# A change to a kernel

A Trainium2 kernel in raw Bass for eight cores. Each change is traced through the code before it is run; then its result is given, and at the end why.

## The inputs

From the reference program:

~~~python
kernel_name = 'mk_recurrent_d1_jaxref_2048_e7dc9e'
def setup_inputs(seed: int = 0):
    np.random.seed(seed)
    _w = jnp.asarray
    def _L0_attn_setup():
        import jax, jax.numpy as jnp
        import numpy as np
        import math
        DIM = 2048
        NUM_HEADS = 32
        HEAD_DIM = DIM // NUM_HEADS
        SEQ_LEN = 2048
        BATCH = 2
        ROPE_BASE = 10000.0
        def apply_rope(inputs, positions):
            head_dim = inputs.shape[-1]
            fraction = 2.0 * jnp.arange(head_dim // 2, dtype=inputs.dtype) / head_dim
            timescale = ROPE_BASE ** fraction
            sinusoid = positions[:, None] / timescale[None, None, :]
            sinusoid = sinusoid[..., None]
            sin = jnp.sin(sinusoid)
            cos = jnp.cos(sinusoid)
            first, second = jnp.split(inputs, 2, axis=-1)
            return jnp.concatenate([first * cos - second * sin, second * cos + first * sin], axis=-1)
        key = jax.random.key(seed)
        ks = jax.random.split(key, 9)
        s = 0.02
        inp = {'x': jax.random.normal(ks[0], (BATCH, SEQ_LEN, DIM), dtype=jnp.float32), 'wq_w': jax.random.normal(ks[1], (DIM, DIM), dtype=jnp.float32) * s, 'wq_b': jnp.zeros((DIM,), dtype=jnp.float32), 'wk_w': jax.random.normal(ks[2], (DIM, DIM), dtype=jnp.float32) * s, 'wk_b': jnp.zeros((DIM,), dtype=jnp.float32), 'wv_w': jax.random.normal(ks[3], (DIM, DIM), dtype=jnp.float32) * s, 'wv_b': jnp.zeros((DIM,), dtype=jnp.float32), 'wo_w': jax.random.normal(ks[4], (DIM, DIM), dtype=jnp.float32) * s, 'wo_b': jnp.zeros((DIM,), dtype=jnp.float32)}
        return inp
    _L0_attn_in = _L0_attn_setup()
    def _L0_ffn_setup():
        import jax, jax.numpy as jnp
        import numpy as np
        EPS = 1e-08
        def _quantize(w):
            gamma = jnp.mean(jnp.abs(w))
            return jnp.clip(jnp.round(w / (gamma + EPS)), -1.0, 1.0)
        def _bitlinear(x, w):
            return jnp.matmul(x, _quantize(w).T)
        key = jax.random.key(seed)
        k1, k2, k3, k4 = jax.random.split(key, 4)
        d, h = (2048, 5632)
        x = jax.random.normal(k1, (4, 2048, d), dtype=jnp.float32)
        w1 = jax.random.normal(k2, (h, d), dtype=jnp.float32)
        w2 = jax.random.normal(k3, (h, d), dtype=jnp.float32)
        w3 = jax.random.normal(k4, (d, h), dtype=jnp.float32)
        return {'x': x, 'w1': w1, 'w2': w2, 'w3': w3}
    _L0_ffn_in = _L0_ffn_setup()
    _d = {
        "L0_attn_x": _L0_attn_in["x"],
        "L0_attn_wq_w": _L0_attn_in["wq_w"],
        "L0_attn_wq_b": _L0_attn_in["wq_b"],
        "L0_attn_wk_w": _L0_attn_in["wk_w"],
        "L0_attn_wk_b": _L0_attn_in["wk_b"],
        "L0_attn_wv_w": _L0_attn_in["wv_w"],
        "L0_attn_wv_b": _L0_attn_in["wv_b"],
        "L0_attn_wo_w": _L0_attn_in["wo_w"],
        "L0_attn_wo_b": _L0_attn_in["wo_b"],
        "L0_ffn_w1": _L0_ffn_in["w1"],
        "L0_ffn_w2": _L0_ffn_in["w2"],
        "L0_ffn_w3": _L0_ffn_in["w3"],
    }
    _x0 = _d["L0_attn_x"]
    _d["L0_attn_x"] = jax.random.normal(jax.random.fold_in(jax.random.key(seed), 1), (8, 2048, 2048), dtype=_x0.dtype)
    del _x0
    return _d
~~~

## The kernel

This version passes the check below. Parts that the changes do not touch are left out, as marked.

~~~python
import contextlib
import math
import numpy as np
import ml_dtypes
import concourse.bass as bass
import concourse.mybir as mybir
from concourse.bass_utils import run_bass_kernel_spmd
F32 = mybir.dt.float32
BF16 = mybir.dt.bfloat16
AF = mybir.ActivationFunctionType
ALU = mybir.AluOpType
AX = mybir.AxisListType
class Cfg:
    def __init__(self, L=2048, NH=32, H=5632):
        self.L = L
        self.NH = NH
        self.HD = 64
        self.D = NH * self.HD
        self.H = H
        self.LT = L // 128
        self.DT = self.D // 128
        self.HT = H // 128
        self.OC = self.D // 512
        self.QB = L // 512
def build_nc(cfg: Cfg):
    L, D, H, NH = cfg.L, cfg.D, cfg.H, cfg.NH
    LT, DT, HT, OC, QB = cfg.LT, cfg.DT, cfg.HT, cfg.OC, cfg.QB
    NPR = NH // 2
    NSG = NPR // 4
    HH = HT // 2
    nc = bass.Bass("TRN2", target_bir_lowering=False, detect_race_conditions=False)
    es = contextlib.ExitStack()
    x_in = nc.dram_tensor("x", [L, D], F32, kind="ExternalInput")
    wqk = nc.dram_tensor("wqk", [NPR * 128, DT * 256], F32, kind="ExternalInput")
    wv = nc.dram_tensor("wv", [OC * 128, DT * 512], F32, kind="ExternalInput")
    wo = nc.dram_tensor("wo", [OC * 128, DT * 512], F32, kind="ExternalInput")
    w1 = nc.dram_tensor("w1", [H, D], F32, kind="ExternalInput")
    w2 = nc.dram_tensor("w2", [H, D], F32, kind="ExternalInput")
    w3 = nc.dram_tensor("w3", [H, D], F32, kind="ExternalInput")
    bqk_c = nc.dram_tensor("bqk", [128, 2 * NPR], F32, kind="ExternalInput")
    bv_c = nc.dram_tensor("bv", [1, D], F32, kind="ExternalInput")
    bo_c = nc.dram_tensor("bo", [1, D], F32, kind="ExternalInput")
    tab_c = nc.dram_tensor("tab_c", [NPR * 128, 2 * L], BF16, kind="ExternalInput")
    cst_c = nc.dram_tensor("cst_c", [128, 320], BF16, kind="ExternalInput")
    sel_c = nc.dram_tensor("sel_c", [128, 2], F32, kind="ExternalInput")
    out_t = nc.dram_tensor("out", [L, D], F32, kind="ExternalOutput")
    ctx_sc = nc.dram_tensor("ctx_sc", [D, L], BF16, kind="Internal")
    s_sc = nc.dram_tensor("s_sc", [L, D], BF16, kind="Internal")
    hid_sc = nc.dram_tensor("hid_sc", [LT * 128, HT * 128], BF16, kind="Internal")
    def SEM(n):
        return es.enter_context(nc.semaphore(n))
    TOP = nc.sbuf_top
    X_SZ = DT * L * 2
    V_SZ = 4 * LT * 192 * 2
    O_XNT = (TOP - (X_SZ + 2 * V_SZ + 94208)) // 64 * 64
    O_V0 = O_XNT + X_SZ
    O_V1 = O_V0 + V_SZ
    O_WQK = O_V1 + V_SZ
    O_WV = O_WQK + 16384
    O_QK = O_WV + 16384
    O_ROPE = O_QK + 16384
    O_TAB = O_ROPE + 12288
    O_EXP = O_TAB + 8192
    O_CS = O_EXP + 6144
    O_R = O_CS + 4096
    O_CTX = O_R + 2048
    O_GAM = O_CTX + 4096
    assert O_GAM + 8192 <= TOP
    nc.sbuf_top = O_XNT
    def SB(n, sh, dt):
        return es.enter_context(nc.sbuf_tensor(n, sh, dt))
    def AT(n, sh, dt, off):
        return nc.alloc_sbuf_tensor_at(n, sh, dt, offset=off)
    cst = SB("cst", [128, 320], BF16)
    ones_f = SB("ones_f", [128, 128], F32)
# ... lines 76 to 79 left out
    sel, gs, thv, nthv, epsb = small[:, 0:2], small[:, 2:5], small[:, 5:8], small[:, 8:11], small[:, 11:12]
# ... lines 81 to 86 left out
    XNT = AT("XNT", [128, DT * L], BF16, O_XNT)
    V = [AT("V0", [128, 4 * LT * 192], BF16, O_V0), AT("V1", [128, 4 * LT * 192], BF16, O_V1)]
# ... lines 89 to 98 left out
    tab = AT("tab", [128, 2 * L], BF16, O_TAB)
    expb = [AT(f"expb{i}", [128, 1024], BF16, O_EXP + 2048 * i) for i in range(3)]
    cs = AT("cs", [128, 1024], F32, O_CS)
    rr = AT("rr", [128, 512], F32, O_R)
    ctxo = [AT(f"ctxo{i}", [128, 512], BF16, O_CTX + 1024 * i) for i in range(QB)]
    gch = [AT(f"gch{i}", [128, 1024], F32, O_GAM + 4096 * i) for i in range(2)]
    wos = [AT("wo0", [128, DT * 512], BF16, O_WV), AT("wo1", [128, DT * 512], BF16, O_V0)]
    pc_at = [O_WQK, O_WQK + 4096, O_V0 + 16384, O_V0 + 20480, O_WQK + 8192, O_WQK + 12288, O_TAB, O_TAB + 4096,
             O_ROPE, O_ROPE + 4096, O_ROPE + 8192, O_GAM, O_GAM + 4096, O_QK, O_QK + 4096]
    piece = [AT(f"piece{i}", [128, L], BF16, pc_at[i]) for i in range(NPR - 1)]
    bob = AT("bob", [128, D], BF16, O_V1)
    stile = [AT(f"stile{i}", [128, 512], BF16, O_V1 + 4096 + 1024 * i) for i in range(4)]
    stg = [AT(f"stg{i}", [128, DT * 128], F32, O_V1 + (8192, 16384, 0)[i]) for i in range(3)]
    wb = [AT(f"wb{i}", [128, DT * 128], BF16, (O_QK + 8192, O_QK + 12288, O_EXP, O_CS)[i]) for i in range(4)]
    sgb = [AT("sgb0", [128, 512], F32, O_EXP + 4096), AT("sgb1", [128, 512], F32, O_R)]
    hidb = [AT(f"hidb{i}", [128, 512], BF16, O_CTX + 1024 * i) for i in range(4)]
    w3s = [AT(f"w3s{i}", [128, 512], F32, O_GAM + 2048 * i) for i in range(2)]
    g3 = [AT(f"g3_{i}", [128, D], F32, O_WV + 8192 * i) for i in range(2)]
    w3a_at = ([O_V0 + 2048 * i for i in range(12)] + [O_WQK + 2048 * i for i in range(8)]
              + [O_QK + 2048 * i for i in range(4)] + [O_ROPE + 2048 * i for i in range(6)]
              + [O_TAB + 2048 * i for i in range(4)] + [O_GAM + 4096 + 2048 * i for i in range(2)]
              + [O_WV + 2048 * i for i in range(8)])
    w3a = [AT(f"w3a{i}", [128, 1024], BF16, w3a_at[i]) for i in range(HT)]
    w3b_at = ([O_XNT + 2048 * i for i in range(32)] + [O_QK + 8192 + 2048 * i for i in range(4)]
              + [O_EXP, O_EXP + 2048, O_CS, O_CS + 2048, O_CTX, O_CTX + 2048, O_EXP + 4096, O_R])
    w3b = [AT(f"w3b{i}", [128, 1024], BF16, w3b_at[i]) for i in range(HT)]
    hch = [AT(f"hch{i}", [128, HH * 128], BF16, O_V1 + 5632 * i) for i in range(3)]
    xob = AT("xob", [128, 1024], F32, O_V1 + 16896)
    sob = AT("sob", [128, 1024], BF16, O_V1 + 20992)
    with contextlib.ExitStack() as ps_a:
        sc = [ps_a.enter_context(nc.psum_tensor(f"sc{i}", [128, 1024], F32)) for i in range(2)]
        psc = ps_a.enter_context(nc.psum_tensor("psc", [128, 1024], F32))
        R = [ps_a.enter_context(nc.psum_tensor(f"ring{i}", [128, 512], F32)) for i in range(2)]
    with contextlib.ExitStack() as ps_b:
        pstr = [ps_b.enter_context(nc.psum_tensor(f"pstr{i}", [128, 1024], BF16)) for i in range(4)]
    with contextlib.ExitStack() as ps_c:
        px1 = [ps_c.enter_context(nc.psum_tensor(f"px1_{i}", [128, 512], F32)) for i in range(4)]
        px2 = [ps_c.enter_context(nc.psum_tensor(f"px2_{i}", [128, 512], F32)) for i in range(4)]
    with contextlib.ExitStack() as ps_d:
        po = [ps_d.enter_context(nc.psum_tensor(f"po{i}", [128, 1024], F32)) for i in range(4)]
# ... lines 139 to 141 left out
    d_wqk = [SEM("d_wqk0"), SEM("d_wqk1")]
    d_wv, d_bv = SEM("d_wv"), SEM("d_bv")
    d_sw = [SEM("d_swap0"), SEM("d_swap1")]
    d_g = [SEM("d_gamma0"), SEM("d_gamma1")]
    d_ctx = [SEM(f"d_ctx_st{i}") for i in range(QB)]
    d_wo = [SEM("d_wo0"), SEM("d_wo1")]
    d_bo = SEM("d_bo")
    d_pc = SEM("d_pieces")
    d_st = [SEM(f"d_s_st{i}") for i in range(4)]
    d_stg = [SEM(f"d_stg{i}") for i in range(3)]
    d_g3 = [SEM("d_g3_0"), SEM("d_g3_1")]
    d_w3s = [SEM("d_w3s0"), SEM("d_w3s1")]
    d_w3p = [SEM("d_w3p0"), SEM("d_w3p1")]
    d_hst = [SEM(f"d_hid_st{i}") for i in range(4)]
    d_hch = [SEM(f"d_hch{i}") for i in range(3)]
    d_xob, d_sob, d_out = SEM("d_xob"), SEM("d_sob"), SEM("d_out")
    v_ms, g_ms = SEM("v_memsets"), SEM("g_memsets")
    v_st, a_sd, v_rs, v_xc = SEM("v_stats"), SEM("a_std"), SEM("v_rstd"), SEM("v_centred")
    p_tr, a_xnt = SEM("p_transposed"), SEM("a_xnt")
    p_it = SEM("p_item")
    a_qk, v_ro, g_sq = SEM("a_qk_evicted"), SEM("v_rope"), SEM("g_square")
    v_v, v_nr, v_nx, a_ln, v_sel = SEM("v_v"), SEM("v_norm"), SEM("v_normmax"), SEM("a_lognorm"), SEM("v_sel")
    a_m, v_neg = SEM("a_bound"), SEM("v_bound")
    p_sc, a_ex, v_mk, p_av = SEM("p_scores"), SEM("a_exp"), SEM("v_masked"), SEM("p_context")
    v_cs, a_r, v_cx = SEM("v_ctx_copied"), SEM("a_reciprocal"), SEM("v_ctx")
    v_gr, v_gs, p_th, v_th = SEM("v_gamma"), SEM("v_gamma_sum"), SEM("p_threshold"), SEM("v_threshold")
    v_o = SEM("v_oproj")
    p_f1, p_f2 = SEM("p_x1"), SEM("p_x2")
    v_q, v_g3, v_q3 = SEM("v_w12_ternary"), SEM("v_w3_gamma"), SEM("v_w3_ternary")
    a_sg, v_hd = SEM("a_sigmoid"), SEM("v_hidden")
    p_hc, a_g, v_sg, v_ou = SEM("p_down"), SEM("a_silu"), SEM("v_gated"), SEM("v_out")
    STEPS = [(p, qb, kt) for p in range(NPR) for qb in range(QB) for kt in range(4 * qb + 4)]
    NT = len(STEPS)
    SPP = NT // NPR
    NB = NPR * QB
    MK = [0]
    for (p, qb, kt) in STEPS:
        MK.append(MK[-1] + (1 if kt >= 4 * qb else 0))
    BLK_END = {t: p * QB + qb for t, (p, qb, kt) in enumerate(STEPS) if kt == 4 * qb + 3}
    NMM = {"q": DT, "k": DT, "v": DT, "o": DT, "n": 2, "m": 1, "g": 1}
    ITEMS, BANK, PREV = [], [], []
    user = [-1, -1]
    longs = [0]
    def new_item(kind, a, b):
        if NMM[kind] == DT:
            bank = longs[0] % 2
            longs[0] += 1
        else:
            bank = longs[0] % 2
        ITEMS.append((kind, a, b))
        BANK.append(bank)
        PREV.append(user[bank])
        user[bank] = len(ITEMS) - 1
        return len(ITEMS) - 1
    STARTUP = []
    def startup_item(kind, a, b):
        STARTUP.append((kind, a, b, new_item(kind, a, b)))
    for lb in range(4):
        for j in range(4):
            lt = 4 * lb + j
            STARTUP.append(("t", lt, 0, 0))
            if lt >= 4:
                startup_item("v", 0, lt - 4)
        startup_item("q", 0, lb)
        startup_item("k", 0, lb)
    startup_item("v", 0, 12)
    startup_item("n", 0, 0)
    startup_item("v", 0, 13)
    startup_item("n", 0, 1)
    startup_item("v", 0, 14)
    startup_item("v", 0, 15)
    startup_item("n", 0, 2)
    startup_item("n", 0, 3)
    startup_item("m", 0, 0)
    CHUNK = [[] for _ in range(NT)]
    ENDS = [[] for _ in range(NT + 9)]
    def place(item, m, t):
        if CHUNK[t] and CHUNK[t][-1][0] == item:
            CHUNK[t][-1] = (item, CHUNK[t][-1][1], m + 1)
        else:
            CHUNK[t].append((item, m, m + 1))
        if m + 1 == NMM[ITEMS[item][0]]:
            ENDS[t].append(item)
    def fill(base, seq, inside, steps):
        tot = DT * len(seq) + sum(NMM[i[0]] for i in inside.values())
        k = 0
# ... lines 228 to 237 left out
    for p in range(NPR - 1):
        P = p + 1
# ... lines 240 to 256 left out
    O_IN = 10
# ... lines 258 to 262 left out
    NIT = len(ITEMS)
    IDX = {s: i for i, s in enumerate(ITEMS)}
    ended = [s[3] for s in STARTUP if s[0] != "t"] + [i for ends in ENDS for i in ends] + list(range(
        IDX[("o", 0, O_IN)] if O_IN < LT else IDX[("o", 1, 0)], NIT))
    FIN = {item: i + 1 for i, item in enumerate(ended)}
    assert len(ended) == NIT and len(FIN) == NIT
    QKH = {}
    ORD = {}
    cnt = {"qk": 0, "v": 0, "n": 0, "m": 0, "g": 0, "o": 0}
    for item in ended:
        kind, a, b = ITEMS[item]
# ... lines 274 to 276 left out
        if kind in "qk":
            QKH[4 * a + 2 * (b // 2) + (kind == "k")] = cnt[c]
    ROPE_AT = [[] for _ in range(NT)]
    SQ_AT = [[] for _ in range(NT)]
# ... lines 281 to 285 left out
    SEL_AT = [-1] * NT
    for p in range(1, NPR):
        SEL_AT[(p - 1) * SPP + 37] = p
    NG1 = 2 * HT
    NG = 2 * NG1
    GSTEPS = (NPR - 2) * SPP + 20
    def g_upto(t):
        return min(t, GSTEPS) * NG // GSTEPS
    NW = 2 * HT
    NU = HT * 4
    NP = HT * 4
    NN = 2 * LT
    NK = 2 * NN
    U3 = 4 * (HH + 1)
    def p3_upto(u):
        return max(0, u - U3) * 2 * HT // (NU - U3)
    def gamma_src(j):
        jj = j % NG1
        return (w1, w2)[j // NG1].ap()[(jj // 2) * 128:(jj // 2) * 128 + 128, (jj % 2) * 1024:(jj % 2) * 1024 + 1024]
    def w3_piece(j):
        half, ht, q = j // (2 * HT), (j // 2) % HT, j % 2
        return ht, half * 1024 + q * 512, (w3a, w3b)[half][ht][:, q * 512:(q + 1) * 512]
    def out_slice(n, t):
        return t.ap()[(n % LT) * 128:(n % LT) * 128 + 128, (n // LT) * 1024:(n // LT) * 1024 + 1024]
    def sp_program(e):
        def swap(h):
            s = h % 2
            e.wait_ge(a_qk, QKH[h])
            if h >= 2:
                e.wait_ge(v_ro, 3 * (h - 1))
            for q in range(4):
                e.dma_start(out=qs[s][q * 32:q * 32 + 32, :],
                            in_=qe[s][(q ^ 1) * 32:(q ^ 1) * 32 + 32, :]).then_inc(d_sw[s], 16)
        def tab_load(p):
            if p >= 1:
                e.wait_ge(v_ro, 12 * p)
            e.dma_start(out=tab[:, :], in_=tab_c.ap()[p * 128:(p + 1) * 128, :]).then_inc(d_tab, 16)
        def gamma_load(j):
            if j >= 2:
                e.wait_ge(v_gr, j - 1)
            e.dma_start(out=gch[j % 2][:, :], in_=gamma_src(j)).then_inc(d_g[j % 2], 16)
        def ctx_store(b):
            p, qb = b // QB, b % QB
            e.wait_ge(v_cx, 2 * (b + 1))
            e.dma_start(out=ctx_sc.ap()[p * 128:(p + 1) * 128, qb * 512:(qb + 1) * 512],
                        in_=ctxo[qb][:, :]).then_inc(d_ctx[qb], 16)
        def piece_load(i):
            for qb in range(QB):
                e.wait_ge(d_ctx[qb], 16 * (i + 1))
            e.dma_start(out=piece[i][:, :], in_=ctx_sc.ap()[i * 128:(i + 1) * 128, :]).then_inc(d_pc, 16)
        def s_store(u):
            oc, lt = u // LT, u % LT
            e.wait_ge(v_o, u + 1)
            e.dma_start(out=s_sc.ap()[lt * 128:(lt + 1) * 128, oc * 512:(oc + 1) * 512],
                        in_=stile[u % 4][:, :]).then_inc(d_st[u % 4], 16)
        def w12_load(i):
            if i >= 3:
                e.wait_ge(v_q, 2 * (i - 2))
            e.dma_start(out=stg[i % 3][:, :],
                        in_=(w1, w2)[i % 2].ap()[(i // 2) * 128:(i // 2) * 128 + 128, :]).then_inc(d_stg[i % 3], 16)
        def g3_load(j):
            if j >= 2:
                e.wait_ge(v_g3, j - 1)
            e.dma_start(out=g3[j % 2][:, :], in_=w3.ap()[j * 128:(j + 1) * 128, :]).then_inc(d_g3[j % 2], 16)
        def w3_load(j):
            ht, c0, _ = w3_piece(j)
            if j >= 2:
                e.wait_ge(v_q3, 2 * (j - 1))
            e.dma_start(out=w3s[j % 2][:, :],
                        in_=w3.ap()[ht * 128:(ht + 1) * 128, c0:c0 + 512]).then_inc(d_w3s[j % 2], 16)
        def hid_load(k):
            lt, half = (k // 2) % LT, k % 2
            e.wait_ge(d_hst[lt // 4], 16 * (HH if k == 0 else HT))
            if k < 3:
                e.wait_ge(v_q, 2 * NW)
            else:
                e.wait_ge(p_hc, k - 2)
            e.dma_start(out=hch[k % 3][:, :],
                        in_=hid_sc.ap()[lt * 128:(lt + 1) * 128,
                                        half * HH * 128:(half + 1) * HH * 128]).then_inc(d_hch[k % 3], 16)
        e.dma_start(out=cst[:, :], in_=cst_c.ap()).then_inc(d_cst, 16)
        e.dma_start(out=bqk[:, :], in_=bqk_c.ap()).then_inc(d_bqk, 16)
        e.dma_start(out=sel[:, :], in_=sel_c.ap()).then_inc(d_sel, 16)
        for lt in range(LT):
            if lt >= 3:
                e.wait_ge(v_xc, lt - 2)
            e.dma_start(out=xs[lt % 3][:, :], in_=x_in.ap()[lt * 128:(lt + 1) * 128, :]).then_inc(d_x[lt % 3], 16)
            if lt == 8:
                tab_load(0)
# ... lines 375 to 382 left out
        for t in range(NT + 6):
            if t < NT:
# ... lines 385 to 394 left out
                if t == (NPR - 2) * SPP + 2:
                    e.wait_ge(p_av, 2 * SPP * 12)
                    e.wait_ge(p_it, FIN[IDX[("k", NPR - 2, 3)]])
                    for i in range(4):
                        piece_load(i)
# ... lines 400 to 403 left out
                if t == (NPR - 2) * SPP + 31:
                    e.wait_ge(p_it, FIN[IDX[("k", NPR - 1, 3)]])
                    piece_load(4)
                    piece_load(5)
                if t == (NPR - 2) * SPP + 36:
                    e.wait_ge(v_ro, 12 * NPR)
                    e.wait_ge(p_it, FIN[IDX[("n", NPR - 1, 3)]])
                    for i in range(6, 11):
                        piece_load(i)
# ... lines 413 to 453 left out
    def act_program(e):
        def evict_qk(item):
            kind, p, lb = ITEMS[item]
            h = 4 * p + 2 * (lb // 2) + (kind == "k")
            c = 2 * p + (kind == "k")
            e.wait_ge(p_it, FIN[item])
            if h >= 2:
                e.wait_ge(v_ro, 3 * (h - 1))
            e.activation(qe[h % 2][:, (lb % 2) * 512:(lb % 2) * 512 + 512], R[BANK[item]][:, :], AF.Identity,
                         bias=bqk[:, c:c + 1]).then_inc(a_qk, 1)
        def log_norm(p):
            e.wait_ge(v_nx, 2 * (p + 1))
            if p >= 1:
                e.wait_ge(v_sel, p)
            e.activation(lnx[:, :], nx[:, 1:2], AF.Ln).then_inc(a_ln, 1)
        def bound(item):
            p = ITEMS[item][1]
            e.wait_ge(p_it, FIN[item])
            if p >= 1:
                e.wait_ge(v_neg, p)
            e.activation(mex[:, :], R[BANK[item]][:, 0:2], AF.Exp).then_inc(a_m, 1)
        def reciprocal(b):
            e.wait_ge(v_cs, 2 * (b + 1))
            if b >= 1:
                e.wait_ge(v_cx, 2 * b)
            e.activation(rr[0:64, :], cs[64:128, 0:512], AF.Ln, scale=2.0 ** 52).then_inc(a_r, 1)
            e.activation(rr[64:128, :], cs[0:64, 512:1024], AF.Ln, scale=2.0 ** 52).then_inc(a_r, 1)
            e.wait_ge(a_r, 3 * b + 2)
            e.activation(rr[:, :], rr[:, :], AF.Exp, bias=rsc[:, :], scale=-1.0).then_inc(a_r, 1)
        e.preload_act_table_set("sqrt_and_others")
        e.wait_ge(v_ms, 3)
        e.wait_ge(d_bqk, 16)
        for (kind, a, b, item) in [("t0", 0, 0, 0)] + STARTUP:
            if kind in ("t", "t0"):
                lt = a + 1 if kind == "t" else 0
                if lt < LT:
                    e.wait_ge(v_st, 5 * (lt + 1))
                    if lt >= 2:
                        e.wait_ge(v_rs, lt - 1)
                    e.activation(std[lt % 2][:, :], mv[lt % 2][:, 1:2], AF.Sqrt, bias=epsb[:, :]).then_inc(a_sd, 1)
                if kind == "t":
                    for half in range(2):
                        e.wait_ge(p_tr, 2 * a + half + 1)
                        e.copy(bass.AP(XNT, (a // 4) * DT * 512 + half * 8 * 512 + (a % 4) * 128,
                                       [[DT * L, 128], [512, 8], [1, 128]]),
                               bass.AP(pstr[(a % 2) * 2 + half], 0,
                                       [[1024, 128], [128, 8], [1, 128]])).then_inc(a_xnt, 1)
            elif kind in "qk":
                evict_qk(item)
            elif kind == "m":
                e.preload_act_table_set("natural_log_exp_and_others")
                log_norm(0)
                bound(item)
        for t in range(NT + 5):
            if t < NT:
                p = STEPS[t][0]
                off = max(0, STEPS[t][2] - 4 * STEPS[t][1]) * 128
                if t % SPP == 0:
                    e.wait_ge(v_neg, p + 1)
                for h in range(2):
                    e.wait_ge(p_sc, 2 * t + h + 1)
                    if t >= 3:
                        e.wait_ge(p_av, 2 * (t - 3) + h + 1)
                    e.activation(expb[t % 3][:, h * 512:h * 512 + 512 - off],
                                 sc[t % 2][:, h * 512:h * 512 + 512 - off], AF.Exp,
                                 bias=negm[p % 2][:, h:h + 1], scale=0.125).then_inc(a_ex, 1)
            for item in ENDS[t - 2] if t >= 2 else []:
                if ITEMS[item][0] in "qk":
                    evict_qk(item)
                elif ITEMS[item][0] == "m":
                    bound(item)
            if t < NT and SEL_AT[t] >= 0:
                log_norm(SEL_AT[t])
            if t - 4 in BLK_END:
                reciprocal(BLK_END[t - 4])
        def hid_store(u):
            ht, lb = u // 4, u % 4
            e.wait_ge(v_hd, u + 1)
            e.dma_start(out=bass.AP(hid_sc, lb * 4 * 128 * HT * 128 + ht * 128,
                                    [[HT * 128, 128], [128 * HT * 128, 4], [1, 128]]),
                        in_=hidb[lb][:, :].rearrange("p (a c) -> p a c", a=4)).then_inc(d_hst[lb], 16)
        e.preload_act_table_set("sigmoid_and_others")
        e.wait_ge(v_cx, 2 * NB)
        for u in range(NU):
            e.wait_ge(p_f1, u + 1)
            if u >= 2:
                e.wait_ge(v_hd, u - 1)
            e.activation(sgb[u % 2][:, :], px1[u % 4][:, :], AF.Sigmoid).then_inc(a_sg, 1)
            if u >= 1:
                hid_store(u - 1)
        hid_store(NU - 1)
        def out_load(n):
            e.dma_start(out=xob[:, :], in_=out_slice(n, x_in)).then_inc(d_xob, 16)
            e.dma_start(out=sob[:, :], in_=out_slice(n, s_sc)).then_inc(d_sob, 16)
# ... lines 548 to 567 left out
    def pe_program(e):
        def bank_free(item):
            if PREV[item] >= 0:
                kind = ITEMS[PREV[item]][0]
                sem = {"q": a_qk, "k": a_qk, "v": v_v, "n": v_nr, "m": a_m, "g": v_th, "o": v_o}[kind]
                e.wait_ge(sem, ORD[PREV[item]])
# ... lines 574 to 627 left out
        for (kind, a, b, item) in STARTUP:
# ... lines 629 to 640 left out
        def scores(t):
# ... lines 642 to 649 left out
            for h in range(2):
                e.matmul(sc[t % 2][:, h * 512:h * 512 + 512 - off],
                         kT[p % 2][h * 64:h * 64 + 64, kt * 128:kt * 128 + 128],
                         qT[p % 2][h * 64:h * 64 + 64, qb * 512 + off:qb * 512 + 512],
                         start=True, stop=True).then_inc(p_sc, 1)
        def context(t):
            p, qb, kt = STEPS[t]
# ... lines 657 to 664 left out
            for h in range(2):
                if kt == 0 and p + qb > 0:
                    e.wait_ge(v_cs, 2 * (p * QB + qb) - 1 + h)
                c = pl * LT * 192 + kt * 192 + h * 64
# ... lines 669 to 675 left out
                scores(t + 2)
            for (item, m0, m1) in CHUNK[t]:
                run_item(item, m0, m1)
            context(t)
        for u in range(O_IN, OC * LT):
            run_item(IDX[("o", u // LT, u % LT)], 0, DT)
        for u in range(NU):
            ht, lb = u // 4, u % 4
            if u == 0:
                e.wait_ge(v_cs, 2 * NB)
            if u == 2:
                e.wait_ge(v_o, OC * LT)
            if u == U3 - 4:
                e.wait_ge(v_gs, 3)
                e.wait_ge(v_hd, u - 3)
                e.matmul(px1[u % 4][:, 0:1], ones_f[:, :], gs[:, 2:3], start=True, stop=True).then_inc(p_th, 1)
                e.wait_ge(v_th, 3)
            for k, (pp, sem) in enumerate(((px1, p_f1), (px2, p_f2))):
                i = 2 * ht + k
                if lb == 0:
                    e.wait_ge(v_q, 2 * (i + 1))
                if u >= 4:
                    e.wait_ge(v_hd, u - 3)
                for dt in range(DT):
                    ins = e.matmul(pp[u % 4][:, :], wb[i % 4][:, dt * 128:(dt + 1) * 128],
                                   XNT[:, (lb * DT + dt) * 512:(lb * DT + dt) * 512 + 512],
                                   start=(dt == 0), stop=(dt == DT - 1))
                ins.then_inc(sem, 1)
        for n in range(NN):
            if n == LT:
                e.wait_ge(v_q3, 2 * NP)
            elif n == 0:
                e.wait_ge(v_q3, NP)
            if n >= 4:
                e.wait_ge(v_ou, n - 3)
            else:
                e.wait_ge(v_hd, (NU - 2, NU, NU - 2, NU)[n])
            if n < NN - 1:
                for half in range(2):
                    k = 2 * n + half
                    e.wait_ge(d_hch[k % 3], 16 * (k // 3 + 1))
                    for h in range(HH):
                        ht = half * HH + h
                        for c in range(2):
                            ins = e.matmul(po[n % 4][:, c * 512:(c + 1) * 512],
# ... lines 721 to 735 left out
    def dve_program(e):
        def stats(lt):
            b = lt % 2
            e.wait_ge(d_x[lt % 3], 16 * (lt // 3 + 1))
            if lt >= 2:
                e.wait_ge(a_sd, lt - 1)
                e.wait_ge(v_xc, lt - 1)
            for j in range(4):
                e.bn_stats(st6[b][:, 6 * j:6 * j + 6], xs[lt % 3][:, j * 512:(j + 1) * 512]).then_inc(v_st, 1)
            e.wait_ge(v_st, 5 * lt + 4)
            e.bn_aggr(mv[b][:, :], st6[b][:, :]).then_inc(v_st, 1)
        def centre(lt):
            b = lt % 2
            e.wait_ge(a_sd, lt + 1)
            e.reciprocal(rstd[b][:, :], std[b][:, :]).then_inc(v_rs, 1)
            e.wait_ge(v_rs, lt + 1)
            if lt >= 2:
                e.wait_ge(p_tr, 2 * (lt - 1))
            e.tensor_scalar(xc[b][:, :], xs[lt % 3][:, :], mv[b][:, 0:1], rstd[b][:, 0:1],
                            ALU.subtract, ALU.mult).then_inc(v_xc, 1)
        def evict_v(item):
            g, lt = ITEMS[item][1], ITEMS[item][2]
            e.wait_ge(p_it, FIN[item])
            if lt == 0:
                e.wait_ge(d_bv, 16 * (g + 1))
                if g == 1:
                    e.wait_ge(p_tr, 2 * LT)
                elif g >= 2:
                    e.wait_ge(p_av, 2 * 4 * SPP * (g - 1))
            e.tensor_tensor(bass.AP(V[g % 2], lt * 192, [[4 * LT * 192, 128], [LT * 192, 4], [128, 2], [1, 64]]),
                            bass.AP(R[BANK[item]], 0, [[512, 128], [128, 4], [64, 2], [1, 64]]),
                            bass.AP(bvb, 0, [[512, 128], [128, 4], [64, 2], [1, 64]]), ALU.add).then_inc(v_v, 1)
        def norm(item):
            p, lb = ITEMS[item][1], ITEMS[item][2]
            e.wait_ge(p_it, FIN[item])
            if p >= 1:
                e.wait_ge(v_nx, 2 * p)
            e.tensor_reduce(nm[:, lb:lb + 1], R[BANK[item]][:, :], AX.X, ALU.max).then_inc(v_nr, 1)
            if lb == 3:
                e.wait_ge(v_nr, 4 * (p + 1))
                e.tensor_reduce(nx[:, 0:1], nm[:, :], AX.X, ALU.max).then_inc(v_nx, 1)
                e.wait_ge(v_nx, 2 * p + 1)
                if p >= 1:
                    e.wait_ge(a_ln, p)
                e.tensor_scalar_max(nx[:, 1:2], nx[:, 0:1], 1e-30).then_inc(v_nx, 1)
        def select(p):
            e.wait_ge(a_ln, p + 1)
            if p >= 1:
                e.wait_ge(p_it, FIN[IDX[("m", p - 1, 0)]])
            else:
                e.wait_ge(d_sel, 16)
            e.tensor_scalar_mul(selx[:, :], sel[:, :], lnx[:, 0:1]).then_inc(v_sel, 1)
        def bound(p):
            e.wait_ge(a_m, p + 1)
            if p >= 2:
                e.wait_ge(a_ex, 2 * SPP * (p - 1))
            e.tensor_scalar_mul(negm[p % 2][:, :], mex[:, :], -0.125 * (1 + 2.0 ** -6)).then_inc(v_neg, 1)
        def rope(h):
            p, s = h // 4, h % 2
            c0 = ((h % 4) // 2) * 1024
            dst = (qT, kT)[s][p % 2]
            e.wait_ge(d_sw[s], 64 * (h // 2 + 1))
            e.wait_ge(a_qk, QKH[h])
            if h % 4 == 0:
                e.wait_ge(d_tab, 16 * (p + 1))
                if p >= 2:
                    e.wait_ge(p_sc, 2 * SPP * (p - 1))
                elif p == 1:
                    e.wait_ge(v_xc, LT)
            e.wait_ge(g_sq, h + 1)
            e.tensor_tensor(qe[s][:, :], qe[s][:, :], tab[:, c0:c0 + 1024], ALU.mult).then_inc(v_ro, 1)
            e.tensor_tensor(qs[s][:, :], qs[s][:, :], tab[:, L + c0:L + c0 + 1024], ALU.mult).then_inc(v_ro, 1)
            e.wait_ge(v_ro, 3 * h + 2)
            e.tensor_tensor(dst[:, c0:c0 + 1024], qe[s][:, :], qs[s][:, :], ALU.add).then_inc(v_ro, 1)
        def scale(b):
            qb = b % QB
            e.wait_ge(a_r, 3 * (b + 1))
            if b >= QB:
                e.wait_ge(d_ctx[qb], 16 * (b // QB))
            e.tensor_tensor(ctxo[qb][0:64, :], cs[0:64, 0:512], rr[0:64, :], ALU.mult).then_inc(v_cx, 1)
            e.tensor_tensor(ctxo[qb][64:128, :], cs[64:128, 512:1024], rr[64:128, :], ALU.mult).then_inc(v_cx, 1)
        def o_evict(item):
            oc, lt = ITEMS[item][1], ITEMS[item][2]
            u = oc * LT + lt
            e.wait_ge(p_it, FIN[item])
            if u == 0:
                e.wait_ge(d_bo, 16)
                e.wait_ge(p_av, 2 * SPP * (NPR - 2))
            if u >= 4:
                e.wait_ge(d_st[u % 4], 16 * (u // 4))
            e.tensor_tensor(stile[u % 4][:, :], R[BANK[item]][:, :], bob[:, oc * 512:(oc + 1) * 512],
                            ALU.add).then_inc(v_o, 1)
        def w12_quant(i):
            k = i % 2
            e.wait_ge(d_stg[i % 3], 16 * (i // 3 + 1))
            if i >= 4:
                e.wait_ge((p_f1, p_f2)[k], 4 * (i // 2 - 1))
            e.tensor_scalar(wb[i % 4][:, :], stg[i % 3][:, :], nthv[:, k:k + 1], 1.0,
                            ALU.is_ge, ALU.subtract).then_inc(v_q, 1)
            e.wait_ge(v_q, 2 * i + 1)
            e.scalar_tensor_tensor(wb[i % 4][:, :], stg[i % 3][:, :], thv[:, k:k + 1], wb[i % 4][:, :],
                                   ALU.is_gt, ALU.add).then_inc(v_q, 1)
        def w3_quant(j):
            dst = w3_piece(j)[2]
            if j < 2 * HT:
                e.wait_ge(d_w3s[j % 2], 16 * (j // 2 + 1))
            else:
                e.wait_ge(d_w3p[j % 2], 16 * (j // 2 - HT + 1))
            e.tensor_scalar(dst, w3s[j % 2][:, :], nthv[:, 2:3], 1.0,
                            ALU.is_ge, ALU.subtract).then_inc(v_q3, 1)
            e.wait_ge(v_q3, 2 * j + 1)
            e.scalar_tensor_tensor(dst, w3s[j % 2][:, :], thv[:, 2:3], dst,
                                   ALU.is_gt, ALU.add).then_inc(v_q3, 1)
        e.memset(ones_f[:, :], 1.0).then_inc(v_ms, 1)
        e.memset(epsb[:, :], 1e-5).then_inc(v_ms, 1)
        e.memset(rsc[:, :], 52 * math.log(2.0)).then_inc(v_ms, 1)
        for lt in range(LT + 1):
            if lt < LT:
                stats(lt)
            if lt >= 1:
                centre(lt - 1)
            if lt >= 6:
                evict_v(IDX[("v", 0, lt - 6)])
            if lt == 11:
                rope(0)
            if lt == 12:
                rope(1)
        evict_v(IDX[("v", 0, 11)])
        evict_v(IDX[("v", 0, 12)])
        norm(IDX[("n", 0, 0)])
        rope(2)
        evict_v(IDX[("v", 0, 13)])
        norm(IDX[("n", 0, 1)])
        rope(3)
        evict_v(IDX[("v", 0, 14)])
        evict_v(IDX[("v", 0, 15)])
        norm(IDX[("n", 0, 2)])
        norm(IDX[("n", 0, 3)])
        select(0)
        bound(0)
        for t in range(NT + 6):
            if t < NT and STEPS[t][2] >= 4 * STEPS[t][1]:
                e.wait_ge(a_ex, 2 * (t + 1))
                ex = bass.AP(expb[t % 3], 0, [[1024, 128], [512, 2], [1, 128]])
                e.tensor_tensor(ex, ex, bass.AP(cst, 0, [[320, 128], [0, 2], [1, 128]]), ALU.mult).then_inc(v_mk, 1)
            for item in ENDS[t - 1] if t >= 1 else []:
                kind = ITEMS[item][0]
                if kind == "v":
                    evict_v(item)
                elif kind == "n":
                    norm(item)
                elif kind == "o":
                    o_evict(item)
                elif kind == "g":
                    e.wait_ge(p_it, FIN[item])
                    e.tensor_scalar(thv[:, 0:2], R[BANK[item]][:, 0:2], 0.5 / (H * D), 0.5e-8,
                                    ALU.mult, ALU.add).then_inc(v_th, 1)
                    e.wait_ge(v_th, 1)
                    e.tensor_scalar_mul(nthv[:, 0:2], thv[:, 0:2], -1.0).then_inc(v_th, 1)
            if t - 5 in BLK_END:
                scale(BLK_END[t - 5])
# ... lines 897 to 911 left out
            for j in range(g_upto(t), g_upto(t + 1)):
                e.wait_ge(d_g[j % 2], 16 * (j // 2 + 1))
                e.tensor_reduce(gacc[:, j:j + 1], gch[j % 2][:, :], AX.X, ALU.add,
                                apply_absolute_value=True).then_inc(v_gr, 1)
            if t == GSTEPS:
                for m in range(2):
                    e.wait_ge(v_gr, NG)
                    e.tensor_reduce(gs[:, m:m + 1], gacc[:, m * NG1:(m + 1) * NG1], AX.X, ALU.add).then_inc(v_gs, 1)
        e.wait_ge(v_th, 2)
        for u in range(O_IN, OC * LT):
            o_evict(IDX[("o", u // LT, u % LT)])
# ... lines 923 to 928 left out
        for u in range(NU):
            ht, lb = u // 4, u % 4
            e.wait_ge(p_f2, u + 1)
            e.wait_ge(a_sg, u + 1)
            if u >= 4:
                e.wait_ge(d_hst[lb], 16 * ht)
            e.tensor_tensor(hidb[lb][:, :], sgb[u % 2][:, :], px2[u % 4][:, :], ALU.mult).then_inc(v_hd, 1)
            if lb < 2:
                if 2 * ht + 2 + lb < NW:
                    w12_quant(2 * ht + 2 + lb)
            elif ht < HH:
                j = 2 * ht + lb - 2
                e.wait_ge(d_g3[j % 2], 16 * (j // 2 + 1))
                e.tensor_reduce(gacc[:, NG + j:NG + j + 1], g3[j % 2][:, :], AX.X, ALU.add,
                                apply_absolute_value=True).then_inc(v_g3, 1)
                if j == HT - 1:
                    e.wait_ge(v_g3, HT)
                    e.tensor_reduce(gs[:, 2:3], gacc[:, NG:NG + HT], AX.X, ALU.add).then_inc(v_gs, 1)
                    e.wait_ge(p_th, 1)
                    e.tensor_scalar(thv[:, 2:3], px1[(u + 1) % 4][:, 0:1], 0.5 / (H * D), 0.5e-8,
                                    ALU.mult, ALU.add).then_inc(v_th, 1)
                    e.wait_ge(v_th, 3)
                    e.tensor_scalar_mul(nthv[:, 2:3], thv[:, 2:3], -1.0).then_inc(v_th, 1)
                    e.wait_ge(v_th, 4)
            for j in range(p3_upto(u), p3_upto(u + 1)):
                w3_quant(j)
        for b in range(4):
            e.wait_ge(d_hst[b], 16 * HT)
        e.wait_ge(p_f2, NU)
        for n in range(NN):
            if n < LT:
                for j in range(2 * HT + n * 6, min(2 * HT + n * 6 + 6, NP)):
                    w3_quant(j)
            for c in range(1 if n < NN - 1 else 2):
                cc = slice(0, 1024) if n < NN - 1 else slice(c * 512, (c + 1) * 512)
                e.wait_ge(a_g, n + c + 1)
                e.wait_ge(d_sob, 16 * (n + 1))
                e.tensor_tensor(po[n % 4][:, cc], po[n % 4][:, cc], sob[:, cc], ALU.mult).then_inc(v_sg, 1)
                e.wait_ge(d_xob, 16 * (n + 1))
                e.wait_ge(v_sg, n + c + 1)
                e.tensor_tensor(xob[:, cc], po[n % 4][:, cc], xob[:, cc], ALU.add).then_inc(v_ou, 1)
    def pool_program(e):
        def wqk_load(p, j):
            if p >= 2 and j == 0:
                e.wait_ge(p_it, FIN[IDX[("k", p - 2, 3)]])
            e.dma_start(out=Wqk[p % 2][:, j * 1024:(j + 1) * 1024],
                        in_=wqk.ap()[p * 128:(p + 1) * 128, j * 1024:(j + 1) * 1024]).then_inc(d_wqk[p % 2], 16)
        def wv_load(g, j):
            if g >= 1 and j == 0:
                e.wait_ge(p_it, FIN[IDX[("v", g - 1, LT - 1)]])
                e.wait_ge(v_v, LT * g)
            e.dma_start(out=Wv[:, j * 2048:(j + 1) * 2048],
                        in_=wv.ap()[g * 128:(g + 1) * 128, j * 2048:(j + 1) * 2048]).then_inc(d_wv, 16)
            if j == 3:
                e.dma_start(out=bvb[:, :], in_=bass.AP(bv_c, g * 512, [[0, 128], [1, 512]])).then_inc(d_bv, 16)
        def square(h):
            p, s = h // 4, h % 2
            e.wait_ge(a_qk, QKH[h])
            if h >= 2:
                e.wait_ge(p_it, FIN[IDX[("n", p, 1) if h % 4 >= 2 else ("n", p - 1, 3)]])
            e.tensor_tensor(sq[s][:, :], qe[s][:, :], qe[s][:, :], ALU.mult).then_inc(g_sq, 1)
        def wo_load(oc, j):
            e.dma_start(out=wos[oc % 2][:, j * 2048:(j + 1) * 2048],
                        in_=wo.ap()[oc * 128:(oc + 1) * 128, j * 2048:(j + 1) * 2048]).then_inc(d_wo[oc % 2], 16)
        e.memset(bass.AP(V[0], 64, [[4 * LT * 192, 128], [192, 4 * LT], [1, 64]]), 1.0).then_inc(g_ms, 1)
        e.wait_ge(d_x[0], 16)
# ... lines 995 to 1007 left out
        for t in range(NT):
# ... lines 1009 to 1013 left out
            for h in SQ_AT[t]:
                square(h)
            if i in (28, 31, 34, 37) and p + 3 < NPR:
                wqk_load(p + 3, (i - 28) // 3)
            if t == 12 * SPP + 2:
                e.wait_ge(p_av, 2 * 12 * SPP)
                e.wait_ge(p_it, FIN[IDX[("v", NSG - 1, LT - 1)]])
            if p == 12 and i in (2, 7, 12, 17, 22, 27, 32, 37):
                wo_load(i // 20, (i // 5) % 4)
            if t == 13 * SPP + 4:
                e.wait_ge(p_av, 2 * 13 * SPP)
                e.dma_start(out=bob[:, :], in_=bass.AP(bo_c, 0, [[0, 128], [1, D]])).then_inc(d_bo, 16)
        for oc in range(2, OC):
            e.wait_ge(p_it, FIN[IDX[("o", oc - 2, LT - 1)]])
            for j in range(4):
                wo_load(oc, j)
        e.wait_ge(v_hd, NU)
        for b in range(4):
            e.wait_ge(d_hst[b], 16 * HT)
        for j in range(2 * HT, NP):
            ht, c0, _ = w3_piece(j)
            e.wait_ge(v_q3, 2 * (j - 1))
            e.dma_start(out=w3s[j % 2][:, :],
                        in_=w3.ap()[ht * 128:(ht + 1) * 128, c0:c0 + 512]).then_inc(d_w3p[j % 2], 16)
    with nc.allow_low_precision(reason="bf16 transposes and bf16 staging by design"), \
         nc.Block() as block:
        @block.sync
        def _(e):
            sp_program(e)
        @block.scalar
        def _(e):
            act_program(e)
        @block.tensor
        def _(e):
            pe_program(e)
        @block.vector
        def _(e):
            dve_program(e)
        @block.gpsimd
        def _(e):
            pool_program(e)
    return nc
def make_consts(cfg: Cfg):
    L, NH = cfg.L, cfg.NH
# ... lines 1058 to 1071 left out
def column_blocks(cfg, w, n):
    w = np.asarray(w, np.float32)
    w = w.reshape(w.shape[0] // n, n, cfg.DT, 128)
    return w.transpose(0, 3, 2, 1)
def make_in_maps(cfg, x_all, wq_, bq_, wk_, bk_, wv_, bv_, wo_, bo_, w1_, w2_, w3_, n_cores):
    tab, cst, sel = make_consts(cfg)
    def flat(a):
        return np.ascontiguousarray(a, np.float32).reshape(a.shape[0] * 128, -1)
# ... lines 1080 to 1099 left out
def kernel(L0_attn_x, L0_attn_wq_w, L0_attn_wq_b, L0_attn_wk_w, L0_attn_wk_b,
           L0_attn_wv_w, L0_attn_wv_b, L0_attn_wo_w, L0_attn_wo_b,
           L0_ffn_w1, L0_ffn_w2, L0_ffn_w3):
    cfg = Cfg()
    nc = build_nc(cfg)
    in_maps = make_in_maps(cfg, L0_attn_x, L0_attn_wq_w, L0_attn_wq_b,
                           L0_attn_wk_w, L0_attn_wk_b, L0_attn_wv_w, L0_attn_wv_b,
                           L0_attn_wo_w, L0_attn_wo_b, L0_ffn_w1, L0_ffn_w2,
                           L0_ffn_w3, 8)
    res = run_bass_kernel_spmd(nc, in_maps, core_ids=list(range(8)))
    return np.stack([np.asarray(res.results[b]["out"], np.float32) for b in range(8)])
~~~

## The check

Each version is built for the chip and then run in the instruction-level simulator with its race detector on. The run must end, and the outputs must be finite and agree with the reference within bounds. A version can fail by a data race, a semaphore race, a deadlock, NaN or inf, wrong values, a read of memory that it has not written, or a refusal by the build. The simulator fills memory that was never written with NaN and refuses most reads of bytes that still belong to an earlier tile.

## Change 1, to the kernel above

~~~diff
--- before.py
+++ after.py
@@ -112,7 +112,7 @@
     wb = [AT(f"wb{i}", [128, DT * 128], BF16, (O_QK + 8192, O_QK + 12288, O_EXP, O_CS)[i]) for i in range(4)]
     sgb = [AT("sgb0", [128, 512], F32, O_EXP + 4096), AT("sgb1", [128, 512], F32, O_R)]
     hidb = [AT(f"hidb{i}", [128, 512], BF16, O_CTX + 1024 * i) for i in range(4)]
-    w3s = [AT(f"w3s{i}", [128, 512], F32, O_GAM + 2048 * i) for i in range(2)]
+    w3s = [AT(f"w3s{i}", [128, 512], F32, (O_GAM, O_GAM + 2048, O_EXP + 4096, O_R)[i]) for i in range(4)]
     g3 = [AT(f"g3_{i}", [128, D], F32, O_WV + 8192 * i) for i in range(2)]
     w3a_at = ([O_V0 + 2048 * i for i in range(12)] + [O_WQK + 2048 * i for i in range(8)]
               + [O_QK + 2048 * i for i in range(4)] + [O_ROPE + 2048 * i for i in range(6)]
@@ -151,7 +151,7 @@
     d_stg = [SEM(f"d_stg{i}") for i in range(3)]
     d_g3 = [SEM("d_g3_0"), SEM("d_g3_1")]
     d_w3s = [SEM("d_w3s0"), SEM("d_w3s1")]
-    d_w3p = [SEM("d_w3p0"), SEM("d_w3p1")]
+    d_w3p = [SEM(f"d_w3p{i}") for i in range(4)]
     d_hst = [SEM(f"d_hid_st{i}") for i in range(4)]
     d_hch = [SEM(f"d_hch{i}") for i in range(3)]
     d_xob, d_sob, d_out = SEM("d_xob"), SEM("d_sob"), SEM("d_out")
@@ -202,17 +202,12 @@
             STARTUP.append(("t", lt, 0, 0))
             if lt >= 4:
                 startup_item("v", 0, lt - 4)
+            if lt in (9, 10):
+                startup_item("n", 0, lt - 9)
         startup_item("q", 0, lb)
         startup_item("k", 0, lb)
-    startup_item("v", 0, 12)
-    startup_item("n", 0, 0)
-    startup_item("v", 0, 13)
-    startup_item("n", 0, 1)
-    startup_item("v", 0, 14)
-    startup_item("v", 0, 15)
-    startup_item("n", 0, 2)
-    startup_item("n", 0, 3)
-    startup_item("m", 0, 0)
+    for (kind, b) in (("v", 12), ("v", 13), ("n", 2), ("v", 14), ("n", 3), ("v", 15), ("m", 0)):
+        startup_item(kind, 0, b)
     CHUNK = [[] for _ in range(NT)]
     ENDS = [[] for _ in range(NT + 9)]
     def place(item, m, t):
@@ -305,6 +300,11 @@
     def w3_piece(j):
         half, ht, q = j // (2 * HT), (j // 2) % HT, j % 2
         return ht, half * 1024 + q * 512, (w3a, w3b)[half][ht][:, q * 512:(q + 1) * 512]
+    def w3p_slot(j):
+        i = j - 2 * HT
+        if i < 2 * HT - 8:
+            return i % 4, i // 4 + 1, j - 2 if i < 2 else j - 4
+        return i % 2, (2 * HT - 8) // 4 + (i - (2 * HT - 8)) // 2 + 1, j - 4 if i < 2 * HT - 6 else j - 2
     def out_slice(n, t):
         return t.ap()[(n % LT) * 128:(n % LT) * 128 + 128, (n // LT) * 1024:(n // LT) * 1024 + 1024]
     def sp_program(e):
@@ -500,8 +500,9 @@
                                        [[1024, 128], [128, 8], [1, 128]])).then_inc(a_xnt, 1)
             elif kind in "qk":
                 evict_qk(item)
+                if kind == "k" and b == 3:
+                    e.preload_act_table_set("natural_log_exp_and_others")
             elif kind == "m":
-                e.preload_act_table_set("natural_log_exp_and_others")
                 log_norm(0)
                 bound(item)
         for t in range(NT + 5):
@@ -685,17 +686,18 @@
                 e.wait_ge(v_cs, 2 * NB)
             if u == 2:
                 e.wait_ge(v_o, OC * LT)
-            if u == U3 - 4:
+            if u == U3 - 3:
                 e.wait_ge(v_gs, 3)
                 e.wait_ge(v_hd, u - 3)
-                e.matmul(px1[u % 4][:, 0:1], ones_f[:, :], gs[:, 2:3], start=True, stop=True).then_inc(p_th, 1)
-                e.wait_ge(v_th, 3)
+                e.matmul(px2[u % 4][:, 0:1], ones_f[:, :], gs[:, 2:3], start=True, stop=True).then_inc(p_th, 1)
             for k, (pp, sem) in enumerate(((px1, p_f1), (px2, p_f2))):
                 i = 2 * ht + k
                 if lb == 0:
                     e.wait_ge(v_q, 2 * (i + 1))
                 if u >= 4:
                     e.wait_ge(v_hd, u - 3)
+                if u == U3 - 3 and k == 1:
+                    e.wait_ge(v_th, 3)
                 for dt in range(DT):
                     ins = e.matmul(pp[u % 4][:, :], wb[i % 4][:, dt * 128:(dt + 1) * 128],
                                    XNT[:, (lb * DT + dt) * 512:(lb * DT + dt) * 512 + 512],
@@ -838,13 +840,15 @@
         def w3_quant(j):
             dst = w3_piece(j)[2]
             if j < 2 * HT:
-                e.wait_ge(d_w3s[j % 2], 16 * (j // 2 + 1))
+                s = j % 2
+                e.wait_ge(d_w3s[s], 16 * (j // 2 + 1))
             else:
-                e.wait_ge(d_w3p[j % 2], 16 * (j // 2 - HT + 1))
-            e.tensor_scalar(dst, w3s[j % 2][:, :], nthv[:, 2:3], 1.0,
+                s, n, _ = w3p_slot(j)
+                e.wait_ge(d_w3p[s], 16 * n)
+            e.tensor_scalar(dst, w3s[s][:, :], nthv[:, 2:3], 1.0,
                             ALU.is_ge, ALU.subtract).then_inc(v_q3, 1)
             e.wait_ge(v_q3, 2 * j + 1)
-            e.scalar_tensor_tensor(dst, w3s[j % 2][:, :], thv[:, 2:3], dst,
+            e.scalar_tensor_tensor(dst, w3s[s][:, :], thv[:, 2:3], dst,
                                    ALU.is_gt, ALU.add).then_inc(v_q3, 1)
         e.memset(ones_f[:, :], 1.0).then_inc(v_ms, 1)
         e.memset(epsb[:, :], 1e-5).then_inc(v_ms, 1)
@@ -856,22 +860,19 @@
                 centre(lt - 1)
             if lt >= 6:
                 evict_v(IDX[("v", 0, lt - 6)])
-            if lt == 11:
-                rope(0)
-            if lt == 12:
-                rope(1)
+            if lt in (11, 12):
+                norm(IDX[("n", 0, lt - 11)])
+                rope(lt - 11)
         evict_v(IDX[("v", 0, 11)])
         evict_v(IDX[("v", 0, 12)])
-        norm(IDX[("n", 0, 0)])
         rope(2)
         evict_v(IDX[("v", 0, 13)])
-        norm(IDX[("n", 0, 1)])
         rope(3)
+        norm(IDX[("n", 0, 2)])
         evict_v(IDX[("v", 0, 14)])
-        evict_v(IDX[("v", 0, 15)])
-        norm(IDX[("n", 0, 2)])
         norm(IDX[("n", 0, 3)])
         select(0)
+        evict_v(IDX[("v", 0, 15)])
         bound(0)
         for t in range(NT + 6):
             if t < NT and STEPS[t][2] >= 4 * STEPS[t][1]:
@@ -944,12 +945,13 @@
                 if j == HT - 1:
                     e.wait_ge(v_g3, HT)
                     e.tensor_reduce(gs[:, 2:3], gacc[:, NG:NG + HT], AX.X, ALU.add).then_inc(v_gs, 1)
-                    e.wait_ge(p_th, 1)
-                    e.tensor_scalar(thv[:, 2:3], px1[(u + 1) % 4][:, 0:1], 0.5 / (H * D), 0.5e-8,
-                                    ALU.mult, ALU.add).then_inc(v_th, 1)
-                    e.wait_ge(v_th, 3)
-                    e.tensor_scalar_mul(nthv[:, 2:3], thv[:, 2:3], -1.0).then_inc(v_th, 1)
-                    e.wait_ge(v_th, 4)
+            if u == U3 - 4:
+                e.wait_ge(p_th, 1)
+                e.tensor_scalar(thv[:, 2:3], px2[(u + 1) % 4][:, 0:1], 0.5 / (H * D), 0.5e-8,
+                                ALU.mult, ALU.add).then_inc(v_th, 1)
+                e.wait_ge(v_th, 3)
+                e.tensor_scalar_mul(nthv[:, 2:3], thv[:, 2:3], -1.0).then_inc(v_th, 1)
+                e.wait_ge(v_th, 4)
             for j in range(p3_upto(u), p3_upto(u + 1)):
                 w3_quant(j)
         for b in range(4):
@@ -1032,9 +1034,10 @@
             e.wait_ge(d_hst[b], 16 * HT)
         for j in range(2 * HT, NP):
             ht, c0, _ = w3_piece(j)
-            e.wait_ge(v_q3, 2 * (j - 1))
-            e.dma_start(out=w3s[j % 2][:, :],
-                        in_=w3.ap()[ht * 128:(ht + 1) * 128, c0:c0 + 512]).then_inc(d_w3p[j % 2], 16)
+            s, _, prev = w3p_slot(j)
+            e.wait_ge(v_q3, 2 * (prev + 1))
+            e.dma_start(out=w3s[s][:, :],
+                        in_=w3.ap()[ht * 128:(ht + 1) * 128, c0:c0 + 512]).then_inc(d_w3p[s], 16)
     with nc.allow_low_precision(reason="bf16 transposes and bf16 staging by design"), \
          nc.Block() as block:
         @block.sync
~~~

### Trace

1. The diff, hunk by hunk.
   - `w3s`: four slots; slots 2 and 3 at `O_EXP + 4096` and `O_R`.
   - `d_w3p`: four semaphores.
   - `STARTUP`: n0 and n1 move into the lt = 9 and 10 rounds; the tail becomes v12, v13, n2, v14, n3, v15, m.
   - `w3p_slot(j)`: new helper giving slot, count and previous user.
   - ACT: the log/exp table preload moves from "m" to just after k3.
   - PE: the w3 threshold matmul moves from u = U3-4 into `px1` to u = U3-3 into `px2`; the `v_th` wait moves before k == 1.
   - DVE `w3_quant`: slot and count come from the helper.
   - DVE startup: norms, ropes and evictions are reordered.
   - DVE threshold: moves to u == U3-4 and reads `px2[(u + 1) % 4]`.
   - Pool: loads go to slot s once `prev` is quantised.

2. Constants: HT=44, HH=22, NU=176, U3=92, NP=176. Each w3s slot is 512*4 = 2048 B. `O_EXP` spans 6144 B, so slot 2 takes its last 2048; `O_R` spans 2048. Two more semaphores leave the total below the 256 on the core, of which some are reserved.

3. Do slots 2 and 3 overlap live data? The same bytes are `expb[2]` and `rr` in attention, then `sgb0`, `sgb1`, `w3b[42]` and `w3b[43]`; `wb[2]` ends at O_EXP+4096. sgb is last read by the DVE multiply that increments `v_hd` to 176, and Pool has `e.wait_ge(v_hd, NU)` before its first load. That multiply itself waited on `a_sg`, so the ACT write is ordered as well. The sgb side closes there.

4. `w3b[42]` is written at j = 88+84 = 172, i = 84. Slots 2 and 3 are used only for i < 80, last at i = 78 and 79. Their loads are awaited by the quants of those pieces, and each quant's second instruction sits behind `v_q3 >= 2*j+1`. When i = 84 starts, the quants of i = 80..83 have run with such waits, so reads of 78 and 79 are complete. i = 84..87 use slots 0 and 1 at O_GAM, so source and destination are apart.

5. Helper by hand, i = j-88:
   - i=0: slot 0, n=1, prev j-2=86; Pool waits `v_q3 >= 174`. Slot 0's last SP piece was 86. i=1: slot 1, prev 87, wait 176.
   - i=2: slot 2, n=1, prev 86; the slot is fresh except for sgb, covered in step 3.
   - i=4: slot 0, n=2, prev i=0. Middle, i=40: slot 0, n=11, prev i=36.
   - i=76: slot 0, n=20. i=80: 20+0+1 = 21, prev i=76. i=81: slot 1, n=21, prev i=77.
   - i=82: slot 0, n=22, prev j-2, which is i=80. i=86: 20+3+1 = 24, prev i=84.
   Each slot is reloaded only after the previous quant's second increment, and that quant waited for the previous load. No two loads of one semaphore are in flight, which is the hazard the DMA page warns of. Prev is always below j, so Pool and DVE cannot wait in a cycle.

6. Consumers: PE waits `v_q3 >= 176` at n=0 and 352 at n=16. DVE finishes j=175 at n=14 (172..175). Those totals are unchanged.

7. Threshold. `gs[:, 2:3]` is made when j = 2*21+3-2 = 43, at u=87. PE at u=89 waits `v_gs` 3 and `v_hd` 86; px2[1] was last used at u=85, whose multiply makes v_hd 86. The matmul fills px2[1] column 0. DVE at u=88 reads `px2[89 % 4]` = px2[1] after `p_th` 1. Same bank, same column.

8. Does PE overwrite it early, or collide on the bank? In u=89, k=0 writes px1[1]; k=1 writes px2[1] only after `v_th >= 3`, the increment of the DVE read. px1 and px2 tiles are separate 2 KiB banks. ACT reads px1[1] only after `p_f1` 90. The later start=True overwrites column 0. The bank accesses are ordered.

9. Can it hang? DVE u=88 needs p_f2 89, a_sg 89 and, in `w12_quant(46)`, `p_f1 >= 88`: all come from PE work before u=89. ACT's u=88 needs v_hd 87. PE's u=89 needs v_gs 3 from DVE u=87. No cycle. The first `w3_quant` runs at u=92, where p3_upto(93) = 88//84 = 1, after the `v_th` 4 wait at u=88.

10. Startup on PE now: t8 v4, t9 v5 n0, t10 v6 n1, t11 v7, q2 k2, t12 v8 ... t15 v11, q3 k3, then the tail. Banks by long count: v4→0, v5→1, n0→0, v6→0, n1→1, v7→1, q2→0, k2→1; v12→0, v13→1, n2→0, v14→0, n3→1, v15→1, m→0.

11. DVE iteration 11: stats 11, centre 10 (t8 done), evict v5, norm 0, rope 0. n0 needs v4's eviction, done in iteration 10, and squares 0 and 1, which need only q/k blocks 0 and 1 evicted. Iteration 12: centre 11 needs a_sd 12, from ACT's t10 entry after the t9 copies; evict v6 needs v_nr 1, given by norm 0; norm 1 needs bank 1 free of v5. Iteration 13: v7 needs v_nr 2.

12. Could the ACT evictions of q2 and k2 block? They need v_ro 3 and 6, from ropes 0 and 1 in iterations 11 and 12. DVE iteration 14, centre 13, needs the sqrt in ACT's t12 entry, after k2: already satisfied. Iterations 15 and 16 follow the same pattern.

13. Tail: v11, v12, rope 2, v13, rope 3, norm 2, v14, norm 3, select, v15, bound. `square(2)` waits for n1 and q3, so the sq[0] reads are over. n2 takes v12's bank; v14 waits v_nr 3; n3 takes v13's bank; v15 waits v_nr 4; every release precedes its need. `select(0)` needs ACT's `log_norm(0)`, which needs v_nx 2 from norm 3. m needs v14's eviction. FIN and ORD are rebuilt from the same list, and DVE's v and n order matches it.

14. Table preload: every Sqrt and Copy entry precedes k3, and q3 and k3 use Identity. After it come only Ln and Exp, plus Identity evictions that already run under this set in the main loop. Correct functions stay resident.

15. Unseen: Pool's startup order (995-1007), PE's startup and `run_item` bodies, SP's swap placement, and the placement of sq. The old n0 already had to be fed before v13, and the new one needs only squares whose inputs are earlier. Nothing printed shows a conflict.

16. Weighing: no fault found. The riskiest new access is the Pool load into slots 2 and 3 over sgb and the later `w3b[42]`/`w3b[43]`. It is closed by `e.wait_ge(v_hd, NU)` and by `i < 2 * HT - 8` switching back to two slots. The remaining risk is the hidden Pool startup order against the earlier n0. The forecast is a pass.

Verdict before the run: it passes the check (chance of passing: 90 in 100).

### Result

The version passed the check. It also gave the right result on a Trainium2 chip.

## Why change 1 passed

A near version failed with a data race:

~~~text
RaceCondition: Single-core race (core 0)
WRITE(w3s0_111) without proper synchronization with prior op READ(w3s0_111) which is DVE instruction #1828, but this WRITE is only synchronized with DVE instructions through #1826. The current op is SDMA packets on SWDGE queue 0 (qPoolDynamic) engines 0,1,2,3,4,5,6,7,8,9,10,11,12,13,14,15 (#101 on engine 0).
[cut]
~~~

From that version to this one:

~~~diff
--- before.py
+++ after.py
@@ -304,5 +304,5 @@
         i = j - 2 * HT
         if i < 2 * HT - 8:
-            return i % 4, i // 4 + 1, j - 4
+            return i % 4, i // 4 + 1, j - 2 if i < 2 else j - 4
         return i % 2, (2 * HT - 8) // 4 + (i - (2 * HT - 8)) // 2 + 1, j - 4 if i < 2 * HT - 6 else j - 2
     def out_slice(n, t):
@@ -1036,5 +1036,5 @@
             ht, c0, _ = w3_piece(j)
             s, _, prev = w3p_slot(j)
-            e.wait_ge(v_q3, 2 * (min(prev, 2 * HT - 1) + 1) if j < 2 * HT + 4 else 2 * (prev + 1))
+            e.wait_ge(v_q3, 2 * (prev + 1))
             e.dma_start(out=w3s[s][:, :],
                         in_=w3.ap()[ht * 128:(ht + 1) * 128, c0:c0 + 512]).then_inc(d_w3p[s], 16)
~~~

The likeliest break was Pool's first prefetch into `w3s[0]`. With HT=44, SP's pieces end at j=87, so slot 0's last reader is piece 86, whose quant raises `v_q3` to 174. Slot 1's is piece 87, at 176.

The passing helper returns `j - 2 if i < 2`, so j=88 waits for 2*(86+1)=174 and j=89 for 176. Slots 2 and 3 have no earlier w3s reader.

The near version returned `j - 4`. For j=88 that is 84, `min(84, 87)` changes nothing, and Pool waited only for 170. `e.wait_ge(v_hd, NU)` orders Pool behind the multiply of u=175. Pieces 86 and 87 are quantised after that multiply, since `p3_upto(175)` is 86 and `p3_upto(176)` is 88. The message names `w3s0`, a Pool-queue write, and DVE synchronised only through #1826 against a read at #1828. Likely #1826 is that multiply and #1828 the `scalar_tensor_tensor` of piece 86. Piece 89's wait of 172 was short in the same way; the message does not show it.

For j=88 to 91 the `min` never bites, so the helper's return line decides. The rule is from the code and the message: a DMA may overwrite a slot that another engine reads only after a wait that covers the slot's last reader.

The trace in hindsight. Step 5 decided it: it ran i=0 and i=1 across the change from two slots to four and found waits 174 and 176, exactly what the near version lacked. Step 16 ranked the overlay on `sgb` and `w3b` higher; that is closed too, by `v_hd` and the return to two slots. Step 15 rested on left-out Pool, PE and SP lines, and step 12 on unseen swap placement. The pass settles those doubts about startup order for the simulator, and the separate chip run gave the right result.

To carry over. When a buffer ring grows from two slots to four midway, compute for each slot's first new load who last read it under the old indexing, and check that the wait value covers that reader's last increment.
